# Patch embedding, attention and a two-of-eight routed expert layer

A Trainium2 kernel in raw Bass, and a series of changes to it. Each change is traced through the code, then its result is given.

Five tiles of tokens are embedded on PE while ACT squares the inputs for the first normalisation and GpSimd or the Vector engine adds the squares; attention, a second normalisation and routing follow in three groups of tiles. The expert weights arrive as 64 pieces, eight per expert, through the seven slots of `stage`: SP loads a piece, ACT copies its high half in `high_parts` and counts it in `hi_done`, and GpSimd or the Vector engine writes the remainder in `take_rest` and counts it in `split_pool` or `split_vec`, which frees the slot for the piece seven later. The expert loop runs three steps per chunk of rows: PE products, `silu` on ACT, `gate` on the Vector engine, and a transpose back through PE. ACT and the Vector engine go on taking pieces inside that loop, and PE calls `wait_split` before it starts each expert. Each engine runs its own instruction stream, and the semaphores order the streams against each other.

## The inputs

The reference program's inputs, by name, type and shape:

~~~text
x: float32 [64, 4, 96, 96]
L0_tok_ln1_g: float32 [4096]
L0_tok_ln1_b: float32 [4096]
L0_tok_W_proj: float32 [4096, 192]
L0_tok_b_proj: float32 [192]
L0_tok_ln2_g: float32 [192]
L0_tok_ln2_b: float32 [192]
L0_attn_theta: float32 [96]
L0_attn_W_combine: float32 [192, 96]
L0_ffn_router_w: float32 [8, 192]
L0_ffn_Wg: float32 [8, 768, 192]
L0_ffn_Wu: float32 [8, 768, 192]
L0_ffn_Wd: float32 [8, 192, 768]
~~~

## The kernel

This version passes the check below. Parts that the changes do not touch are left out, as marked.

~~~python
import math
from contextlib import ExitStack
import concourse.bass as bass
from concourse import mybir
def vit_tower(nc, x, ln1_g, ln1_b, w_proj, b_proj, ln2_g, ln2_b, theta, w_comb, router,
              w_exp, out, slot_x):
    f32 = mybir.dt.float32
    f16 = mybir.dt.float16
    bf16 = mybir.dt.bfloat16
    i32 = mybir.dt.int32
    u32 = mybir.dt.uint32
    ALU = mybir.AluOpType
    ACT = mybir.ActivationFunctionType
    AX = mybir.AxisListType.X
    TILES, P, KT, TOKX = x.shape
    TOK = TOKX - 1
    ONE_Q = TOK // 32 * 32
    D = w_proj.shape[1]
    D2 = D - P
    KD = KT * P
    SEQ = 9
    IMGS = TOK // SEQ
    SPARE = 128
    NTOK = out.shape[0] - SPARE
    LAST = NTOK - (TILES - 1) * TOK
    Q = theta.shape[0]
    HEADS = 12
    DK = Q // HEADS
    HB = 4
    HA = HEADS // HB
    DX = DK + 1
    E, _, EW = w_exp.shape
    HID = 768
    W2 = 2 * HID
    BLK = 256
    STEPS = HID // BLK
    HT = BLK // P
    CHUNK = P
    MORE = (2 * NTOK - 1) // CHUNK
    CHUNKS = E + MORE
    ROW = D + (P - D2) + 2
    NP = 8
    PW = EW // NP
    STAGES = 7
    NW = 8
    GROUPS = [(0, 2), (2, 4), (4, 5)]
    EPS = 1e-5
    BIG = 512.0
    MAGIC = 1.5 * 2.0 ** 23
    FULL_TURN = 6.283185
    TWO_PI_A = 6.28125
    TWO_PI_B = 2 * math.pi - TWO_PI_A
    RSQRT_SEED = float(0x5F1FFFF9)
    RSQRT_STEPS = ((0.703952253, 0.703952253 * 2.38924456), (0.5 * (1 + 3.2e-7), 1.5 * (1 + 3.2e-7)))
    EARLY = 4
    YB = 4
    PB = 4
    POOL_PIECES = 40
    X1 = 2
    def on_pool(n):
        return n < POOL_PIECES
    def splits_of(n, pool):
        return sum(on_pool(i) == pool for i in range(n + 1))
    def splits(n):
        return splits_of(n, on_pool(n))
    def spread(ap, dim, n):
        shape = list(ap.shape)
        shape[dim] = n
        return ap.broadcast_to(shape)
    ctx = ExitStack()
    with ctx:
        def sb(name, shape, dt=f32):
            return ctx.enter_context(nc.sbuf_tensor(name, shape, dt))
        def sem(name):
            return ctx.enter_context(nc.semaphore(name))
        experts = sb("experts", [P, E * EW])
        flat = experts[:, :]
        hi_w = flat.bitcast(f16)
        lo_w = flat.bitcast(bf16)
        at = EARLY * EW
        gw = flat[:, at:at + KT * (D + 1)].rearrange("p (k d) -> p k d", k=KT)
        at += KT * (D + 1)
        xbuf = flat[:, at:at + 2 * KT * TOKX].rearrange("p (b k t) -> p b k t", b=2, k=KT)
        at += 2 * KT * TOKX
        GS = 4
        NG = KT // GS
# ... lines 87 to 90 left out
        def carve(size, dt=f32):
            nonlocal at
            at += size
            assert at <= E * EW
            return flat[:, at - size:at].bitcast(dt)
# ... lines 96 to 147 left out
        QAB = TILES * 2 * HEADS * 4 * DK // 2
        PRB = HB * HA * TOK
        ANG = 2 * 3 * TOK + 2 * Q
# ... lines 151 to 153 left out
        def probs(t):
            return probs2[t % 2].rearrange("p (b a t) -> p b a t", b=HB, a=HA)
# ... lines 156 to 159 left out
        def ssq(t):
            return ssq3 if t == 2 else ssq2[:, t % 2]
        turns = shared[:, QAB + PRB + 2 * 3 * TOK:QAB + PRB + 2 * 3 * TOK + 2 * Q]
        xnT = shared[:, QAB + PRB:QAB + PRB + 2 * 3 * TOK].rearrange("p (k t n) -> p k t n", k=2, t=3)
        TP = TOK + 1
# ... lines 165 to 182 left out
        HALF = E // 2
# ... lines 184 to 197 left out
        def reuse_shared(words, dt=f32):
            nonlocal at2
            at2 += words
            assert at2 <= QAB + PRB + ANG
            return shared[:, at2 - words:at2].bitcast(dt)
# ... lines 203 to 212 left out
        PARTS = 2 * D
# ... lines 214 to 217 left out
        def picks(c):
            return picks3[:, c % PB] if c % PB < 3 else picks1
        BANK = 512
        ps = ctx.enter_context(nc.psum_tensor("ps", [P, 8 * BANK], f32))
        def pcol(b, off, n, rows=P):
            return ps[0:rows, b * BANK + off:b * BANK + off + n]
        Y_BANKS = (3, 6)
        ps_qT = pcol(7, 0, BANK).bitcast(f16)
        def emb_at(t):
            return t * 256
        def ssq_at(t):
            return (7 * BANK + 400 if t < 2 else t // 2 * BANK + 500) + t
        def in_group(g, off, n, rows):
            return ps[0:rows, g * BANK + off:g * BANK + off + n]
        LOGITS = BANK - 2 * E
        def in_bank(g, off, width, n):
            return ps[0:TOK, g * BANK:g * BANK + n * 256].rearrange("p (t c) -> p t c", c=256)[:, :, off:off + width]
        SCRATCH = 468
        def scratch(g, n, off=0):
            return ps[0:TOK, g * BANK + SCRATCH + off:g * BANK + SCRATCH + off + n]
# ... lines 238 to 313 left out
        N_CONSTS = 7 * 16
        KC = KT // NW
        NSTEP = CHUNKS * STEPS
        def vec_ssq(t):
            return t % 2 == 1
        def wait_added(eng, t, j):
            if t < 0 or j < 1:
                return
            eng.wait_ge(sq_used_vec if vec_ssq(t) else sq_used_pool, (NG - 1) * (t // 2) + j)
        def wait_x(eng, t, j):
            if t == 0:
                eng.wait_ge(x0_in[j], 16)
            elif t == 1:
                eng.wait_ge(x1_in[j * X1 // NW], 16)
            else:
                eng.wait_ge(x_in[t % 2], 16 * (t // 2))
        def wait_split(eng, n):
            for pool in (True, False):
                if count := splits_of(n, pool):
                    eng.wait_ge(split_pool if pool else split_vec, count)
        def wait_rows(eng, c):
            d = c - E
            eng.wait_ge(xc_in[d % 4], 16 * (d // 4 + 1))
        def take_rest(eng, ops, n):
            e, j = divmod(n, NP)
            to = 2 * e * EW + j * PW
            eng.wait_ge(hi_done, n + 1)
            ops.tensor_tensor(lo_w[:, to + EW:to + EW + PW], stage[:, n % STAGES, :], hi_w[:, to:to + PW],
                              ALU.subtract).then_inc(split_pool if on_pool(n) else split_vec, 1)
        block = ctx.enter_context(nc.Block())
        @block.sync
        def _(sp):
            def load_x(t):
                if t >= 2:
                    sp.wait_ge(tok_done, t - 1)
                    sp.wait_ge(sq_ready, NG * (t - 1))
                sp.dma_start(xbuf[:, t % 2], x[t]).then_inc(x_in[t % 2], 16)
            def load_w(j):
                ks = slice(j * KC, (j + 1) * KC)
                sp.dma_start(wraw[:, ks, :], wsrc[:, ks, :]).then_inc(w_in[j], 16)
            def load_pieces(n0, n1):
                for n in range(n0, n1):
                    e, j = divmod(n, NP)
                    k = n % STAGES
                    if n >= STAGES:
                        sp.wait_ge(split_pool if on_pool(n - STAGES) else split_vec, splits(n - STAGES))
                    sp.dma_start(stage[:, k, :], w_exp[e, :, j * PW:(j + 1) * PW]).then_inc(stage_in[k], 16)
            sp.dma_start(gcol[:, :], ln1_g).then_inc(gain_in, 16)
            sp.dma_start(bcol[:, :], ln1_b).then_inc(bias_in, 16)
            wsrc = w_proj.rearrange("(p k) d -> p k d", p=P)
            load_w(0)
            for j in range(NW):
                if j == 0:
                    sp.dma_start(xbuf[:, 0, 0:KC, :], x[0, :, 0:KC, :]).then_inc(x0_in[0], 16)
                    load_w(1)
                else:
                    ks = slice(j * KC, (j + 1) * KC)
                    if j + 1 < NW:
                        load_w(j + 1)
                    sp.dma_start(xbuf[:, 0, ks, :], x[0, :, ks, :]).then_inc(x0_in[j], 16)
            sp.wait_ge(x0_in[5], 16)
            for j in range(X1):
                ks = slice(j * KT // X1, (j + 1) * KT // X1)
                sp.dma_start(xbuf[:, 1, ks, :], x[1, :, ks, :]).then_inc(x1_in[j], 16)
            for dst, src in ((theta_b, theta), (bproj_b, b_proj), (ln2g_b, ln2_g), (ln2b_b, ln2_b)):
                sp.dma_start(dst[:, :], spread(src.rearrange("(o n) -> o n", o=1), 0, P)).then_inc(consts_in, 16)
            sp.dma_start(wcomb[:, :], w_comb).then_inc(consts_in, 16)
            sp.dma_start(rt1[:, :], router[0:P, :]).then_inc(consts_in, 16)
            sp.dma_start(rt2[:, :], router[P:D, :]).then_inc(consts_in, 16)
            load_pieces(0, 5)
            load_x(2)
            load_pieces(5, 9)
            load_x(3)
            load_pieces(9, 12)
            load_x(4)
            load_pieces(12, 16)
            sp.wait_ge(pool_consts, 1)
            slots = slot_x.rearrange("(c p) w -> p c w", p=CHUNK)[:, E:CHUNKS, :]
            sp.dma_start(slots[:, :, 0:ROW], spread(blank[:, :].rearrange("p (o w) -> p o w", o=1), 1, MORE)).then_inc(blank_out, 16)
            sp.dma_start(out[NTOK:NTOK + SPARE, :], blank[0:SPARE, 0:D]).then_inc(blank_out, 16)
            load_pieces(16, 20)
            sp.wait_ge(blank_out, 32)
            sp.dma_start(slots[:, :, ROW - 2:ROW - 1].bitcast(i32), spare_row[:, :].rearrange("p (c o) -> p c o", o=1),
                         allow_slow_non_contiguous=True).then_inc(blank_out, 16)
            load_pieces(20, 44)
            sp.wait_ge(xn_ready, len(GROUPS))
            for a, n, rows in ((0, TILES - 1, TOK), (TILES - 1, 1, LAST)):
                sp.dma_start(out[a * TOK:a * TOK + n * rows, :].rearrange("(t p) d -> p t d", p=rows),
                             h1[0:rows, a:a + n, :]).then_inc(out_base, 16)
            load_pieces(44, NP * E)
            sp.wait_ge(scattered, 16 * 2 * TILES)
            for c in range(E, CHUNKS):
                d = c - E
                if d >= 4:
                    sp.wait_ge(y_out[(c - 4) % YB], 16 * ((c - 4) // YB + 1))
                sp.dma_start(xc[:, d % 4, :], slot_x[c * CHUNK:(c + 1) * CHUNK, :]).then_inc(xc_in[d % 4], 16)
            for j in range(YB):
                sp.wait_ge(y_out[j], 16 * (CHUNKS // YB))
        @block.gpsimd
        def _(pool):
            steps = [0]
            def link(ins):
                steps[0] += 1
                ins.then_inc(pchain, 1)
                pool.wait_ge(pchain, steps[0])
# ... lines 419 to 440 left out
            def square_adds(t):
                acc = ssq(t)
                for j in range(1, NG):
                    added = (NG - 1) * (t // 2) + j
                    pool.wait_ge(sq_ready, NG * t + j + 1)
                    g.tensor_tensor(acc, acc, sq[:, ((NG - 1) * t + j) % 2], ALU.add).then_inc(sq_used_pool, 1)
                    pool.wait_ge(sq_used_pool, added)
                g.tensor_tensor(acc[:, 0:2], acc[:, 0:2], acc[:, 2:4], ALU.add).then_inc(ssq_ready_pool, 1)
            def rests(n0, n1):
                for n in range(n0, n1):
                    if on_pool(n):
                        take_rest(pool, g, n)
            def low_parts(gr):
                t0, t1 = GROUPS[gr]
                pool.wait_ge(parts_high, gr + 1)
                g.tensor_tensor(parts[0:TOK, t0:t1, D:P + P], xs[0:TOK, t0:t1, 0, P:D], parts[0:TOK, t0:t1, P:D], ALU.subtract)
                g.tensor_tensor(parts[0:TOK, t0:t1, P + P:], xs[0:TOK, t0:t1, 0, 0:P], parts[0:TOK, t0:t1, 0:P],
                                ALU.subtract).then_inc(parts_ready, 1)
            pool.wait_ge(gw_ready, NW // 2)
            square_adds(0)
            rests(0, 5)
            g.tensor_copy(c_iota[:, :, :], c_iota_i[:, :, :])
            g.tensor_copy(home[:, :], home_i[:, :])
            link(g.tensor_copy(away[:, :], away_i[:, :]))
            square_adds(2)
            rests(5, 14)
            square_adds(4)
            for t in range(TILES):
                for k in range(2):
                    g.iota(xs[:, t, k, ROW - 2:ROW - 1].bitcast(i32), pattern=[[0, 1]], base=t * TOK, channel_multiplier=1)
            rests(14, 32)
            low_parts(0)
            rests(32, 35)
            low_parts(1)
            rests(35, 37)
            low_parts(2)
            rests(37, POOL_PIECES)
            pool.wait_ge(hot_ready, 1)
            pool.wait_ge(place_ready, 1)
            g.tensor_tensor(meta[0:TOK, :, :, 0], spread(row_no[0:TOK, :].rearrange("p (t o) -> p t o", o=1), 2, E),
                            place[0:TOK, 0:TILES, :], ALU.subtract)
            pool.wait_ge(share_ready, 1)
            link(g.tensor_tensor(wsel[0:TOK, 1, :], wsel[0:TOK, 0, :], gexp[0:TOK, :], ALU.mult))
            for k in range(2):
                last = g.tensor_tensor(wboth[0:TOK, k], hot[0:TOK, k], spread(wsel[0:TOK, k, :].rearrange("p (t o) -> p t o", o=1), 2, E), ALU.mult)
            link(last)
            link(g.tensor_tensor(wboth[0:TOK, 2], wboth[0:TOK, 0], wboth[0:TOK, 1], ALU.add))
            link(g.tensor_copy(meta[0:TOK, :, :, 1], wboth[0:TOK, 2]))
            link(g.tensor_tensor(wboth[0:TOK, 0], wboth[0:TOK, 2], meta[0:TOK, :, :, 1], ALU.subtract))
            g.tensor_scalar(meta[0:TOK, :, :, 2], wboth[0:TOK, 0], 4096.0, None, ALU.mult).then_inc(meta_ready, 1)
            def over(w):
                return spread(w.rearrange("p (o e) -> p o e", o=1), 1, TILES)
            link(g.tensor_scalar(full[:, :], place[:, TILES, :], 1.0 / CHUNK, -1.0 / CHUNK - 0.5 + 0.5 / CHUNK, ALU.mult, ALU.add))
            link(g.tensor_scalar(full[:, :], full[:, :], MAGIC, None, ALU.add))
            more, ends = cum[:, 0, HALF:], cum[:, 1, HALF:]
            link(g.tensor_scalar(base[:, :], full[:, :], MAGIC, 0.0, ALU.subtract, ALU.max))
            link(g.tensor_copy(more, base[:, :]))
            link(g.tensor_tensor(ends, more, cum[:, 0, HALF - 1:HALF - 1 + E], ALU.add))
            link(g.tensor_tensor(more, ends, cum[:, 1, HALF - 2:HALF - 2 + E], ALU.add))
            link(g.tensor_tensor(ends, more, cum[:, 0, HALF - 4:HALF - 4 + E], ALU.add))
            g.tensor_tensor(cmp[:, :, :], c_iota[:, :, :], spread(cum[:, 1:2, HALF:], 1, MORE), ALU.subtract)
            link(g.tensor_tensor(base[:, :], ends, base[:, :], ALU.subtract))
            g.tensor_scalar(cmp[:, :, :], cmp[:, :, :], 0.0, None, ALU.is_ge)
            link(g.tensor_scalar(base[:, :], base[:, :], float(CHUNK), None, ALU.mult))
            g.tensor_tensor(cmp[:, :, 0:4], cmp[:, :, 0:4], cmp[:, :, 4:8], ALU.add)
# ... lines 506 to 528 left out
            def scatter_rows(n0, n1):
                for n in range(n0, n1):
                    t, k = divmod(n, 2)
                    rows = TOK if t < TILES - 1 else LAST
                    pool.indirect_dma_start(
                        out=slot_x, out_offset=bass.IndirectOffsetOnAxis(ap=posi[0:rows, k, t:t + 1], axis=0),
                        in_=xs[0:rows, t, k, :], in_offset=None).then_inc(scattered, 16)
            def add_out(c):
                pool.wait_ge(y_ready, c + 1)
                if c < E:
                    rows = slot_row[:, c:c + 1]
                else:
                    wait_rows(pool, c)
                    rows = xc[:, (c - E) % 4, ROW - 2:ROW - 1].bitcast(u32)
# ... lines 543 to 562 left out
        def _(sc):
            a = nc.scalar
            def squares(t, j0, j1):
                for j in range(j0, j1):
                    wait_x(sc, t, j * GS // KC)
                    if j == 0 and t >= 2:
                        if t > 2:
                            sc.wait_ge(ssq_done, 5 - t)
                        else:
                            sc.wait_ge(csum_ready, 1)
                    if j > 2:
                        wait_added(sc, t, j - 2)
                    elif j > 0:
                        wait_added(sc, t - 1, j + NG - 3)
                    dst = ssq(t) if j == 0 else sq[:, ((NG - 1) * t + j) % 2]
                    a.activation(dst, xbuf[:, t % 2, j * GS:(j + 1) * GS, 0:TOK], ACT.Square).then_inc(sq_ready, 1)
            def high_parts(n0, n1):
                for n in range(n0, n1):
                    e, j = divmod(n, NP)
                    to = 2 * e * EW + j * PW
                    if n == NP * 2:
                        sc.wait_ge(csum_ready, 1)
                    if n == NP * EARLY:
                        sc.wait_ge(tok_done, TILES)
                        sc.wait_ge(ssq_done, TILES)
                        sc.wait_ge(blank_out, 48)
                        sc.wait_ge(vec_consts, 1)
                    sc.wait_ge(stage_in[n % STAGES], 16 * (n // STAGES + 1))
                    a.copy(hi_w[:, to:to + PW], stage[:, n % STAGES, :]).then_inc(hi_done, 1)
            def cosine_of(gr):
                t0, t1 = GROUPS[gr]
                n = t1 - t0
                sc.wait_ge(angle_ready, gr + 2)
                a.activation(in_group(gr, n * Q, n * Q, TOK), in_group(gr, 0, n * Q, TOK), ACT.Sin,
                             bias=halfpi[0:TOK, 0:1], scale=-FULL_TURN).then_inc(cos_ready, 1)
                sc.wait_ge(halves_ready, gr + 1)
                both = qhl[0:TOK, 0:n].rearrange("p t h l d -> p (t h) l d")
                one, two = (qab[0:TOK, side, t0:t1].rearrange("p t h r d -> p (t h) r d") for side in range(2))
                a.copy(one.rearrange("p h (o l) d -> p h o (l d)", o=2),
                       spread(both.rearrange("p h (o l) d -> p h o (l d)", o=1), 2, 2))
                for l in range(2):
                    last = a.copy(two[:, :, 2 * l:2 * l + 2, :], spread(both[:, :, l:l + 1, :], 2, 2))
                last.then_inc(qab_ready, n)
            def turned(t):
                sc.wait_ge(qT_done, t + 1)
                a.copy(qabT[:, :, 0:TOK], ps_qT[:, 0:2 * HA * TP].rearrange("p (g t) -> p g t", t=TP)[:, :, 0:TOK]).then_inc(qT_ready, 1)
            def attend(t):
                sc.wait_ge(scores_done, t + 1)
                if t >= 2:
                    sc.wait_ge(pv_done, t - 1)
                elif t == 1:
                    sc.wait_ge(c_bcast, 1)
                a.activation(probs(t)[0:TOK].rearrange("p b a t -> p b (a t)"),
                             ps[0:TOK, 3 * BANK:7 * BANK].rearrange("p (b n) -> p b n", b=HB)[:, :, 0:HA * TOK],
                             ACT.Exp, scale=DK ** -0.5).then_inc(probs_ready, 1)
            def outputs(g):
                t0, t1 = GROUPS[g]
                n = t1 - t0
                sc.wait_ge(oT_done, g + 1)
                if g:
                    sc.wait_ge(proj_done, g)
                a.copy(oT[:, 0:n, :], in_group(g, 0, n * TOK, Q).rearrange("p (t c) -> p t c", t=n)).then_inc(oT_ready, 1)
            def rows(g):
                t0, t1 = GROUPS[g]
                n = t1 - t0
                sc.wait_ge(xn_ready, g + 1)
                sc.wait_ge(xnT_done, g + 1)
                if g:
                    sc.wait_ge(logits_done, g)
                a.copy(xnT[:, 0, 0:n, :], in_group(g, 0, n * TOK, P).rearrange("p (t c) -> p t c", t=n))
                a.copy(xnT[0:D2, 1, 0:n, :], in_group(g, 2 * TOK, n * TOK, D2).rearrange("p (t c) -> p t c", t=n)).then_inc(xnT_ready, 1)
                a.copy(parts[0:TOK, t0:t1, 0:D], xs[0:TOK, t0:t1, 0, 0:D]).then_inc(parts_high, 1)
            def both_choices(g):
                t0, t1 = GROUPS[g]
                for k in range(2):
                    if k:
                        a.copy(xs[0:TOK, t0:t1, k, 0:D], xs[0:TOK, t0:t1, 0, 0:D])
                    last = a.copy(xs[0:TOK, t0:t1, k, D:ROW - 2], xs[0:TOK, t0:t1, 0, P:D])
                last.then_inc(xs_ready, 1)
            def table(n, func):
                a.activation(junk[:, n:n + 1], halfpi[:, 0:1], func)
            def scaled(j):
                sc.wait_ge(w_in[j], 16)
                for k in range(j * KC, (j + 1) * KC):
                    last = a.activation(gw[:, k, 0:D], wraw[:, k, :], ACT.Copy, scale=gcol[:, k:k + 1])
                last.then_inc(gw_scaled, 1)
            sc.wait_ge(gain_in, 16)
            sc.wait_ge(pool_consts, 1)
            table(0, ACT.Square)
            for j in range(1, NW, 2):
                scaled(j)
                squares(0, j // 2, j // 2 + 1)
            sc.wait_ge(tok_done, 1)
            a.copy(c1_row, ps[ONE_Q:TOKX, emb_at(0):emb_at(0) + D]).then_inc(c1_ready, 1)
            squares(0, NW // 2, NW)
            squares(1, 0, 4)
            for j in range(4, NG):
                high_parts(j - 4, j - 3)
                squares(1, j, j + 1)
            high_parts(4, 5)
            turn = ps[0:TOK, 4 * BANK:4 * BANK + Q]
            sc.wait_ge(angle_ready, 1)
            a.activation(turn, turn, ACT.Abs).then_inc(abs_done, 1)
            sc.wait_ge(abs_done, 1)
            a.activation(ctheta[0:TOK, :], turn, ACT.Sin, bias=halfpi[0:TOK, 0:1], scale=-1.0).then_inc(cos_ready, 1)
            squares(2, 0, 4)
            for j in range(4, NG):
                high_parts(1 + j, 2 + j)
                squares(2, j, j + 1)
            squares(3, 0, 2)
            high_parts(9, 10)
            squares(3, 2, 3)
            cosine_of(0)
            squares(3, 3, NG)
            high_parts(10, 13)
            squares(4, 0, 2)
            table(1, ACT.Exp)
            high_parts(13, 14)
            squares(4, 2, 3)
            high_parts(14, 15)
            turned(0)
            squares(4, 3, 4)
            attend(0)
            turned(1)
            squares(4, 4, 5)
            high_parts(15, 16)
            squares(4, 5, 6)
            attend(1)
            squares(4, 6, 7)
            high_parts(16, 17)
            squares(4, 7, NG)
            table(2, ACT.Sin)
            high_parts(17, 19)
            cosine_of(1)
            table(3, ACT.Exp)
            high_parts(19, 20)
            turned(2)
            high_parts(20, 21)
            attend(2)
            turned(3)
            outputs(0)
            high_parts(21, 22)
            attend(3)
            table(4, ACT.Sin)
            high_parts(22, 25)
            cosine_of(2)
            table(5, ACT.Exp)
            high_parts(25, 27)
            turned(4)
            high_parts(27, 28)
            attend(4)
            outputs(1)
            high_parts(28, 32)
            rows(0)
            high_parts(32, 35)
            both_choices(0)
            outputs(2)
            high_parts(35, 36)
            rows(1)
            high_parts(36, 39)
            rows(2)
            high_parts(39, 40)
            both_choices(1)
            sc.wait_ge(gap_ready, 1)
            a.activation(gexp[0:TOK, :], gap[0:TOK, :], ACT.Exp).then_inc(gexp_ready, 1)
            high_parts(40, 41)
            def silu(n):
                sc.wait_ge(gu_done, n + 1)
                if n >= 2:
                    sc.wait_ge(hid_ready, n - 1)
                a.activation(act[:, n % 2, :], pcol(n % 3, 0, BLK), ACT.Silu).then_inc(act_ready, 1)
            def hidden_high(n):
                sc.wait_ge(hidT_done, n + 1)
                a.copy(hh[:, n % 2], pcol(4 + n % 2, 0, BLK).rearrange("p (h t) -> p h t", h=HT)).then_inc(hh_ready, 1)
            def rows_high(c):
                sc.wait_ge(xcT_done, c + 1)
                a.copy(x1h[:, c % 2], pcol(7, 0, 2 * CHUNK).rearrange("p (k t) -> p k t", k=2)).then_inc(xh_ready, 1)
                if c < E:
                    a.copy(x1l[:, c % 2, :], pcol(7, 2 * CHUNK, CHUNK)).then_inc(xcT_ready, 1)
            def finish(c):
                sc.wait_ge(down_done, c + 1)
                if c < E:
                    sc.wait_ge(meta_read, c + 1)
                    w = slot_w[:, 0, c:c + 1]
                else:
                    wait_rows(sc, c)
                    w = xc[:, (c - E) % 4, ROW - 1:ROW]
                if c >= YB:
                    sc.wait_ge(y_out[c % YB], 16 * (c // YB))
                a.activation(yc[:, c % YB, :], pcol(Y_BANKS[c % 2], 0, D), ACT.Copy, scale=w).then_inc(y_ready, 1)
            rows_high(0)
            high_parts(41, 43)
            high = 43
            for n in range(NSTEP):
                c, r = divmod(n, STEPS)
                silu(n)
                if n >= 1:
                    hidden_high(n - 1)
                if r == 1 and c + 1 < CHUNKS:
                    rows_high(c + 1)
                if r == 2 and c:
                    finish(c - 1)
                for _ in range(2 if n < 2 else 1):
                    if high < NP * E:
                        high_parts(high, high + 1)
                        high += 1
                if n == 2:
                    both_choices(2)
            hidden_high(NSTEP - 1)
            finish(CHUNKS - 1)
        @block.vector
        def _(dve):
            v = nc.vector
            steps = [0]
            def link(ins):
                steps[0] += 1
                ins.then_inc(vchain, 1)
                dve.wait_ge(vchain, steps[0])
            def rests(n0, n1):
                for n in range(n0, n1):
                    take_rest(dve, v, n)
            def rsqrt(g, vv, times=1.0):
                t0, t1 = GROUPS[g]
                n = t1 - t0
                w = scratch(g, n, 3 * n)
                at, y = rsi[0:TOK, t0:t1].bitcast(f32), rs[0:TOK, t0:t1]
                link(v.tensor_scalar(rsi[0:TOK, t0:t1], vv.bitcast(i32), -0.5, RSQRT_SEED, ALU.mult, ALU.add))
                for k, (less, more) in enumerate(RSQRT_STEPS):
                    end = times if k else 1.0
                    link(v.tensor_tensor(w, at, vv, ALU.mult))
                    link(v.scalar_tensor_tensor(w, w, -less * end, at, ALU.mult, ALU.mult))
                    link(v.scalar_tensor_tensor(y, w, more * end, at, ALU.add, ALU.mult))
                    at = y
            def spreads(g, src, times=1.0):
# ... lines 797 to 809 left out
            def normalize(g, dst, src, times=1.0):
                spreads(g, src, times)
                for t in range(*GROUPS[g]):
                    d = dst(t)
                    last = v.tensor_scalar(d, src(t)[:, 0:d.shape[1]], mv[0:TOK, t, 0:1], rs[0:TOK, t:t + 1], ALU.subtract, ALU.mult)
                return last
            def reduce_angle(y, k):
                whole, left = y
                link(v.tensor_scalar(whole, left, 1 / (2 * math.pi), MAGIC, ALU.mult, ALU.add))
                link(v.tensor_scalar(k, whole, MAGIC, None, ALU.subtract))
                link(v.scalar_tensor_tensor(left, k, -TWO_PI_A, left, ALU.mult, ALU.add))
                v.scalar_tensor_tensor(left, k, -TWO_PI_B, left, ALU.mult, ALU.add).then_inc(angle_ready, 1)
            def gains(j):
                dve.wait_ge(w_in[j], 16)
                ks = slice(j * KC, (j + 1) * KC)
                v.tensor_tensor(gw[:, ks, 0:D], wraw[:, ks, :], spread(gcol[:, ks].rearrange("p (k o) -> p k o", o=1), 2, D),
                                ALU.mult).then_inc(gw_ready, 1)
            def bias_sum(j):
                for k in range(j * KC, (j + 1) * KC):
                    acc = pcol(6, k % 2 * D, D)
                    if k < 2:
                        ins = v.tensor_scalar(acc, wraw[:, k, :], bcol[:, k:k + 1], None, ALU.mult)
                    else:
                        dve.wait_ge(csum_step, k - 1)
                        ins = v.scalar_tensor_tensor(acc if k < KT - 1 else csum, wraw[:, k, :], bcol[:, k:k + 1], acc, ALU.mult, ALU.add)
                    ins.then_inc(csum_step, 1)
            dve.wait_ge(gain_in, 16)
# ... lines 837 to 869 left out
            def square_adds(t):
                total = pcol(2, 0, GS * TOK).rearrange("p (k t) -> p k t", k=GS)
                acc = ssq(t)
                for j in range(1, NG):
                    term = sq[:, ((NG - 1) * t + j) % 2]
                    dve.wait_ge(sq_ready, NG * t + j + 1)
                    ins = v.tensor_tensor(total if j < NG - 1 else acc, acc if j == 1 else total, term, ALU.add)
                    ins.then_inc(sq_used_vec, 1)
                    wait_added(dve, t, j)
# ... lines 879 to 897 left out
            def front(g):
# ... lines 899 to 931 left out
                link(v.tensor_tensor(q, cosq, row(ctheta), ALU.mult))
                high, low = (qhl[0:TOK, 0:n, :, l, :].rearrange("p t h d -> p (t h) d") for l in range(2))
                qs = angles.rearrange("p (h d) -> p h d", d=DK)
                if g:
                    dve.wait_ge(qab_ready, t0)
                link(v.tensor_copy(high, qs))
                v.tensor_tensor(low, qs, high, ALU.subtract).then_inc(halves_ready, 1)
                v.tensor_copy(qx[0:TOK, t0:t1, :, 0:DK], q.rearrange("p t (h d) -> p t h d", d=DK)).then_inc(q_ready, 1)
            def normed(g):
                t0, t1 = GROUPS[g]
                n = t1 - t0
                dve.wait_ge(proj_done, g + 1)
                link(v.tensor_tensor(h1[0:TOK, t0:t1, :], h0[0:TOK, t0:t1, :],
                                     in_group(g, 0, n * 256, TOK).rearrange("p (t c) -> p t c", c=256)[:, :, 0:D], ALU.add))
                normalize(g, lambda t: xs[0:TOK, t, 0, 0:D], lambda t: h1[0:TOK, t, :]).then_inc(xn_ready, 1)
# ... lines 947 to 978 left out
            def pick(c, val_c):
                if c >= PB:
                    dve.wait_ge(xcT_done, c - PB + 3)
                v.tensor_tensor(picks(c)[0:TOK], spread(slot1[0:TOK, :].rearrange("p (o c) -> p o c", o=1), 1, TILES),
                                spread(val_c, 2, CHUNK), ALU.is_equal).then_inc(picks_ready, 1)
# ... lines 984 to 997 left out
            def gate(n):
                dve.wait_ge(act_ready, n + 1)
                if n >= 2:
                    dve.wait_ge(hidT_done, n - 1)
                v.tensor_tensor(hid[:, n % 2, :], act[:, n % 2, :], pcol(n % 3, BLK, BLK), ALU.mult).then_inc(hid_ready, 1)
            def hidden_low(n):
                dve.wait_ge(hh_ready, n + 1)
                v.tensor_tensor(hl[:, n % 2], pcol(4 + n % 2, 0, BLK).rearrange("p (h t) -> p h t", h=HT), hh[:, n % 2],
                                ALU.subtract).then_inc(hidT_ready, 1)
            def rows_low(c):
                dve.wait_ge(xh_ready, c + 1)
                v.tensor_tensor(x1l[:, c % 2, :], pcol(7, 0, CHUNK), x1h[:, c % 2, 0, :], ALU.subtract)
                v.tensor_tensor(x1h[D2:P, c % 2, 1, :], ps[D2:P, 7 * BANK + CHUNK:7 * BANK + 2 * CHUNK], x1h[D2:P, c % 2, 1, :],
                                ALU.subtract).then_inc(xcT_ready, 1)
            def slot_facts(c):
                dve.wait_ge(xcT_done, c + 3)
                dve.wait_ge(xcT_ready, c + 3)
                facts = pcol(7, 3 * CHUNK, 3)
                v.tensor_scalar(slot_row[:, c:c + 1], facts[:, 0:1], spare_id[:, 0:1], None, ALU.add)
                link(v.tensor_copy(slot_w[:, 1, c:c + 1], facts[:, 1:2]))
                v.scalar_tensor_tensor(slot_w[:, 0, c:c + 1], facts[:, 2:3], 1.0 / 4096, slot_w[:, 1, c:c + 1], ALU.mult, ALU.add).then_inc(meta_read, 1)
            rests(POOL_PIECES, POOL_PIECES + 2)
            rest = POOL_PIECES + 2
            for n in range(NSTEP):
                c, r = divmod(n, STEPS)
                gate(n)
                if n >= 1:
                    hidden_low(n - 1)
                if r == 1 and E <= c + 1 < CHUNKS:
                    rows_low(c + 1)
                if r == 1 and c + 2 < E:
                    pick(c + 2, slot_val[0:TOK, :, c + 2:c + 3])
                if r == 2 and 1 <= c <= E:
                    slot_facts(c - 1)
                for _ in range(2 if n < 2 else 1):
                    if rest < NP * E:
                        rests(rest, rest + 1)
                        rest += 1
            hidden_low(NSTEP - 1)
        @block.tensor
        def _(pe):
            mm = nc.tensor.matmul
            tr = nc.tensor.transpose
            def embed(t, k0, k1):
                m = TOKX if t == 0 else TOK
                dst = ps[0:m, emb_at(t):emb_at(t) + D + 1]
                for k in range(k0, k1):
                    if k % KC == 0 and (t < 2 or k == 0):
                        wait_x(pe, t, k // KC)
                        if t == 0:
                            pe.wait_ge(gw_scaled if k // KC % 2 else gw_ready, k // KC // 2 + 1)
                    last = mm(dst, xbuf[:, t % 2, k, 0:m], gw[:, k, :], start=k == 0, stop=k == KT - 1)
                if k1 == KT:
                    last.then_inc(tok_done, 1)
            def square_sum(t):
                if vec_ssq(t):
                    wait_added(pe, t, NG - 1)
                else:
                    pe.wait_ge(ssq_ready_pool, t // 2 + 1)
                terms = GS if vec_ssq(t) else 2
                for i in range(terms):
                    last = mm(ps[0:TOK, ssq_at(t):ssq_at(t) + 1], ssq(t)[:, i, :], share[:, :], start=i == 0, stop=i == terms - 1)
                last.then_inc(ssq_done, 1)
            def turn_queries(t):
                pe.wait_ge(qab_ready, t + 1)
                if t >= 1:
# ... lines 1064 to 1090 left out
            def turn_outputs(g):
                t0, t1 = GROUPS[g]
                pe.wait_ge(o_ready, g + 1)
                for i in range(t1 - t0):
                    last = tr(in_group(g, i * TOK, TOK, Q), o[0:TOK, i, :], ident[0:TOK, 0:TOK])
                last.then_inc(oT_done, 1)
            def project(g):
                t0, t1 = GROUPS[g]
                pe.wait_ge(oT_ready, g + 1)
                for i in range(t1 - t0):
                    last = mm(in_group(g, i * 256, D, TOK), oT[:, i, :], wcomb[:, :], start=True, stop=True)
                last.then_inc(proj_done, 1)
            def turn_normed(g):
                t0, t1 = GROUPS[g]
                pe.wait_ge(xn_ready, g + 1)
                for i in range(t1 - t0):
                    tr(in_group(g, i * TOK, TOK, P), xs[0:TOK, t0 + i, 0, 0:P], ident[0:TOK, 0:TOK])
                    last = tr(in_group(g, (2 + i) * TOK, TOK, D2), xs[0:TOK, t0 + i, 0, P:D], ident[0:TOK, 0:TOK])
                last.then_inc(xnT_done, 1)
            def route(g):
                t0, t1 = GROUPS[g]
                pe.wait_ge(xnT_ready, g + 1)
                for i in range(t1 - t0):
                    mm(in_group(g, LOGITS + i * E, E, TOK), xnT[:, 0, i, :], rt1[:, :], start=True, stop=False)
                    last = mm(in_group(g, LOGITS + i * E, E, TOK), xnT[0:D2, 1, i, :], rt2[:, :], start=False, stop=True)
                last.then_inc(logits_done, 1)
# ... lines 1117 to 1169 left out
            def seat(c):
                for t in range(TILES):
                    rows = TOK if t < TILES - 1 else LAST
                    mm(pcol(7, 3 * CHUNK, 3), picks(c)[0:rows, t, :], meta[0:rows, t, c, :], start=t == 0, stop=t == TILES - 1)
            def turn_rows(c):
# ... lines 1175 to 1181 left out
                if c < E:
                    pe.wait_ge(picks_ready, c + 1)
                    pe.wait_ge(parts_ready, len(GROUPS))
                    for part_n in range(3):
                        for t in range(TILES):
                            rows = TOK if t < TILES - 1 else LAST
                            last = mm(pcol(7, part_n * CHUNK, CHUNK), parts[0:rows, t, part_n * P:(part_n + 1) * P], picks(c)[0:rows, t, :],
                                      start=t == 0, stop=t == TILES - 1)
                    last.then_inc(xcT_done, 1)
                else:
                    wait_rows(pe, c)
                    d = c - E
# ... lines 1194 to 1198 left out
            TOP = 8 ** MORE - 1
            def offset(c):
                return c * 2 * EW if c < E else pe.snap(offs[c % 2], min_val=0, max_val=(E - 1) * 2 * EW)
            def part_w(which, off, col, n):
                w = hi_w if which == 0 else lo_w
                if isinstance(off, int):
                    at = off + which * EW + col
                    return w[:, at:at + n]
                return w[:, bass.ds(off + (which * EW + col), n)]
# ... lines 1208 to 1218 left out
            def turn_hidden(n):
                pe.wait_ge(hid_ready, n + 1)
                if n >= 2:
                    pe.wait_ge(hidT_ready, n - 1)
                for h in range(HT):
                    last = tr(pcol(4 + n % 2, h * P, P), hid[:, n % 2, h * P:(h + 1) * P], ident[:, :])
                last.then_inc(hidT_done, 1)
# ... lines 1226 to 1240 left out
            for n in range(NSTEP):
                c, r = divmod(n, STEPS)
                if r == 0:
                    if c < E:
                        wait_split(pe, NP * (c + 1) - 1)
                    if c == E:
                        pe.wait_ge(word_ready, 1)
# ... lines 1248 to 1262 left out
def kernel(x, L0_tok_ln1_g, L0_tok_ln1_b, L0_tok_W_proj, L0_tok_b_proj, L0_tok_ln2_g, L0_tok_ln2_b,
# ... lines 1264 to 1267 left out
    P, PATCH, SEQ, IMGS, TILES, BLK = 128, 32, 9, 13, 5, 256
    x = np.asarray(x)
    B, C, H, W = x.shape
    tok = x.reshape(B, C, H // PATCH, PATCH, W // PATCH, PATCH).transpose(0, 2, 4, 3, 5, 1).reshape(B * SEQ, -1)
    K = tok.shape[1]
    KT = K // P
    TOK = IMGS * SEQ
# ... lines 1275 to 1279 left out
    E, HID, D = Wg.shape
# ... lines 1281 to 1294 left out
    args = [nc.dram_tensor(k, a.shape, mybir.dt.from_np(a.dtype), kind="ExternalInput").ap() for k, a in ins.items()]
    n_tok = B * SEQ
    chunks = E + (2 * n_tok - 1) // P
    args.append(nc.dram_tensor("out", (n_tok + 128, D), mybir.dt.float32, kind="ExternalOutput").ap())
    args.append(nc.dram_tensor("slot_x", (chunks * P, 2 * P + 2), mybir.dt.float32, kind="Internal").ap())
# ... lines 1300 to 1303 left out
~~~

## The check

Each version is built for the chip and then run in the instruction-level simulator with its race detector on. The run must end, and the outputs must be finite and agree with the reference within bounds. A version can fail by a data race (a PSUM bank conflict among them), a semaphore race, a deadlock, NaN or inf, wrong values, a read of memory that it has not written, or a refusal by the build. The simulator fills memory that was never written with NaN and refuses most reads of bytes that still belong to an earlier tile.

## Change 1, to the kernel above

~~~diff
--- before.py
+++ after.py
@@ -55,7 +55,7 @@
     EARLY = 4
     YB = 4
     PB = 4
-    POOL_PIECES = 40
+    POOL_PIECES = 42
     X1 = 2
     def on_pool(n):
         return n < POOL_PIECES
@@ -382,9 +382,9 @@
             sp.dma_start(rt2[:, :], router[P:D, :]).then_inc(consts_in, 16)
             load_pieces(0, 5)
             load_x(2)
-            load_pieces(5, 9)
+            load_pieces(5, 8)
             load_x(3)
-            load_pieces(9, 12)
+            load_pieces(8, 12)
             load_x(4)
             load_pieces(12, 16)
             sp.wait_ge(pool_consts, 1)
~~~

The change assigns pieces 40 and 41 to GpSimd instead of the Vector engine, and loads piece 8 after `load_x(3)`. Two things are to be checked: whether the Pool's `hi_done` wait for piece 41 can be met before its `meta` work, and whether each `hi_done` wait of the Vector engine's `rests` is met without a `meta_read` that the same stream signals later.

`take_rest` for piece 41 waits for `hi_done >= 42`. ACT copies piece 41 in `high_parts(41, 43)`, behind `rows_high(0)` and its `xcT_done >= 1`. The printed waits of `turn_rows(0)` are `picks_ready` and `parts_ready`, and the Pool has raised `parts_ready` three times before `rests(37, POOL_PIECES)`. Neither is the Pool's `meta_ready`, so nothing printed holds this wait up.

The Vector engine now begins with `rests(42, 44)` and `rest = 44`. It takes two pieces in each of steps 0 and 1, then 48, 49 and 50 in steps 2, 3 and 4. ACT's schedule is unchanged: 43 to 46 in steps 0 and 1, then 47, 48 and 49 in steps 2 to 4, and 50 in step 5.

In ACT's step 5 (`c` = 1, `r` = 2), `finish(0)` stands ahead of piece 50 and waits for `meta_read >= 1`. `slot_facts(0)` raises that in the Vector engine's step 5, behind piece 50 of step 4. The Vector engine waits for `hi_done` 51 with 50 raised, ACT waits for `meta_read` 1 with 0 raised, and each increment lies behind the other's wait: deadlock.

Verdict: it deadlocks.

Result: the version deadlocked.

~~~text
DeadlockException: Deadlock detected!
simulate(): machine quiescent with 8 timeline(s) still parked — deadlock:
  Core 0: DVE waits for ACT, ACT waits for DVE.
  Core 0: DVE is stuck at I-1973 (TensorTensor, kernel.py:341): hi_done (Sem130) is 50 and must be >= 51. ACT I-1014 (TensorCopy, kernel.py:591) would add 1, but comes 1 instruction after I-1012, where ACT is stuck; 13 more instructions would add to it.
  Core 0: ACT is stuck at I-1012 (Activation, kernel.py:752): meta_read (Sem179) is 0 and must be >= 1. DVE I-1984 (TensorScalarPtr, kernel.py:1018) would add 1, but comes 7 instructions after I-1973, where DVE is stuck; 7 more instructions would add to it.
[cut]
~~~

## Change 2, to the kernel above

~~~diff
--- before.py
+++ after.py
@@ -468,13 +468,13 @@
             for t in range(TILES):
                 for k in range(2):
                     g.iota(xs[:, t, k, ROW - 2:ROW - 1].bitcast(i32), pattern=[[0, 1]], base=t * TOK, channel_multiplier=1)
-            rests(14, 32)
+            rests(14, 34)
             low_parts(0)
-            rests(32, 35)
+            rests(34, 37)
             low_parts(1)
-            rests(35, 37)
+            rests(37, 39)
             low_parts(2)
-            rests(37, POOL_PIECES)
+            rests(39, POOL_PIECES)
             pool.wait_ge(hot_ready, 1)
             pool.wait_ge(place_ready, 1)
             g.tensor_tensor(meta[0:TOK, :, :, 0], spread(row_no[0:TOK, :].rearrange("p (t o) -> p t o", o=1), 2, E),
@@ -655,11 +655,10 @@
             sc.wait_ge(tok_done, 1)
             a.copy(c1_row, ps[ONE_Q:TOKX, emb_at(0):emb_at(0) + D]).then_inc(c1_ready, 1)
             squares(0, NW // 2, NW)
-            squares(1, 0, 4)
-            for j in range(4, NG):
-                high_parts(j - 4, j - 3)
+            squares(1, 0, 3)
+            for j in range(3, NG):
                 squares(1, j, j + 1)
-            high_parts(4, 5)
+                high_parts(j - 3, j - 2)
             turn = ps[0:TOK, 4 * BANK:4 * BANK + Q]
             sc.wait_ge(angle_ready, 1)
             a.activation(turn, turn, ACT.Abs).then_inc(abs_done, 1)
~~~

The change moves some of the Pool's `rests` ahead of its `low_parts` calls and rewrites the Scalar engine's loop around `squares(1, ...)`. Two things are to be checked: whether the rewritten loop keeps `squares` and `high_parts` in an order that satisfies `wait_added` and `hi_done`, and whether the pieces now split before each `low_parts` need no `high_parts` call that depends on that `low_parts`.

With `NG` = 8, the old lines issue squares 0 to 3, piece 0, square 4, piece 1, and so on to square 7, piece 4. The new loop issues square 3, piece 0, square 4, piece 1, up to square 7, piece 4, after squares 0 to 2. The two sequences are the same instruction by instruction. `wait_added(sc, t, j - 2)` still asks for the addition of the square two back, and pieces 0 to 4 still raise `hi_done` from 1 to 5 in order for `rests(0, 5)`.

`low_parts(0)` waits for `rows(0)`. Pieces 32 and 33, now before it, come from `high_parts(32, 35)`, and their loads wait for the splits of 25 and 26. Before `low_parts(1)` the Pool needs pieces 35 and 36, from `high_parts(35, 36)` and from `high_parts(36, 39)` after `rows(1)`. Before `low_parts(2)` it needs 37 and 38, copied ahead of `rows(2)`. The loads of 35 to 38 wait for splits 28 to 31, all inside `rests(14, 34)`. `low_parts` raises only `parts_ready`, which `turn_rows` awaits at three, a count that needs `rows(2)`, and which no `high_parts` call awaits, so every copy can proceed.

Verdict: it passes the check.

Result: the version passed the check.

## Change 3, to the kernel above

~~~diff
--- before.py
+++ after.py
@@ -762,10 +762,9 @@
                     rows_high(c + 1)
                 if r == 2 and c:
                     finish(c - 1)
-                for _ in range(2 if n < 2 else 1):
-                    if high < NP * E:
-                        high_parts(high, high + 1)
-                        high += 1
+                if high < NP * E:
+                    high_parts(high, high + 1)
+                    high += 1
                 if n == 2:
                     both_choices(2)
             hidden_high(NSTEP - 1)
@@ -1029,10 +1028,9 @@
                     pick(c + 2, slot_val[0:TOK, :, c + 2:c + 3])
                 if r == 2 and 1 <= c <= E:
                     slot_facts(c - 1)
-                for _ in range(2 if n < 2 else 1):
-                    if rest < NP * E:
-                        rests(rest, rest + 1)
-                        rest += 1
+                if rest < NP * E:
+                    rests(rest, rest + 1)
+                    rest += 1
             hidden_low(NSTEP - 1)
         @block.tensor
         def _(pe):
~~~

The change makes the Scalar and Vector engines each handle one piece in every step of the expert loop, including the first two. Two things are to be checked: whether `high_parts` raises `hi_done` for each piece before `rests` holds up a step that it needs, and whether the pieces of each expert are split before any `gate` that depends on the PE passing `wait_split` for that expert.

ACT enters the loop with pieces 0 to 42 copied and copies 43 + n in step n. The Vector engine has taken 40 and 41 and takes 42 + n in step n, which needs `hi_done >= 43 + n`. ACT raises that in step n − 1, or before the loop for n = 0. `finish(0)` in ACT's step 5 needs `slot_facts(0)`, which the Vector engine reaches after piece 46 of step 4, and ACT copied 46 in step 3. This place holds.

PE calls `wait_split(pe, NP * (c + 1) - 1)` at step 3c, and piece 8c + 7 is split in step 8c − 35. Expert 6 needs piece 55 at step 18, and it is split in step 13. Expert 7 needs piece 63 at step 21, and it is split in step 21 itself, behind `gate(21)`.

`gate(21)` waits for `act_ready >= 22`. `silu(21)`, which raises it, waits for `gu_done >= 22`. PE's step 21 products read expert 7's weights and stand behind `split_vec >= 24`. Pieces 40 to 62 give 23, and the last increment is behind `gate(21)`: deadlock.

Verdict: it deadlocks.

Result: the version deadlocked.

~~~text
DeadlockException: Deadlock detected!
simulate(): machine quiescent with 5 timeline(s) still parked — deadlock:
  Core 0: DVE waits for ACT, ACT waits for PE, PE waits for DVE.
  Core 0: DVE is stuck at I-2123 (EventSemaphore, just before kernel.py:1001): act_ready (Sem190) is 21 and must be >= 22. ACT I-1146 (Activation, kernel.py:733) would add 1, but comes 1 instruction after I-1145, where ACT is stuck; 26 more instructions would add to it.
  Core 0: ACT is stuck at I-1145 (EventSemaphore, just before kernel.py:733): gu_done (Sem189) is 21 and must be >= 22. PE I-3305 (Matmult, kernel.py:1216) would add 1, but comes 5 instructions after I-3300, where PE is stuck; 26 more instructions would add to it.
[cut]
~~~

## Change 4, to the kernel above

~~~diff
--- before.py
+++ after.py
@@ -665,27 +665,25 @@
             a.activation(turn, turn, ACT.Abs).then_inc(abs_done, 1)
             sc.wait_ge(abs_done, 1)
             a.activation(ctheta[0:TOK, :], turn, ACT.Sin, bias=halfpi[0:TOK, 0:1], scale=-1.0).then_inc(cos_ready, 1)
-            squares(2, 0, 4)
-            for j in range(4, NG):
-                high_parts(1 + j, 2 + j)
+            for j in range(NG):
                 squares(2, j, j + 1)
-            squares(3, 0, 2)
-            high_parts(9, 10)
-            squares(3, 2, 3)
+                if j < 7:
+                    high_parts(5 + j, 6 + j)
+            squares(3, 0, 3)
             cosine_of(0)
             squares(3, 3, NG)
-            high_parts(10, 13)
+            high_parts(12, 14)
             squares(4, 0, 2)
             table(1, ACT.Exp)
-            high_parts(13, 14)
+            high_parts(14, 16)
             squares(4, 2, 3)
-            high_parts(14, 15)
+            high_parts(16, 17)
             turned(0)
             squares(4, 3, 4)
             attend(0)
             turned(1)
             squares(4, 4, 5)
-            high_parts(15, 16)
+            high_parts(17, 18)
             squares(4, 5, 6)
             attend(1)
             squares(4, 6, 7)
~~~

The change interleaves `high_parts` with `squares(2, ...)` one for one and takes several pieces earlier, up to `squares(4, 4, 5)`. Two things are to be checked: whether pieces 9 to 11 can reach `stage` while `squares(2, ...)` is still under way, and whether the `high_parts` ranges of the whole Scalar stream cover each piece exactly once, so that `hi_done` counts pieces as `take_rest` assumes.

`load_pieces(5, 9)` and `load_pieces(9, 12)` stand before `load_x(4)`, the first SP step that needs `sq_ready >= 24` and so the whole of `squares(2, ...)`. `load_x(3)` needs `sq_ready >= 16`. The loads of pieces 9, 10 and 11 wait for the splits of 2, 3 and 4, made in `rests(0, 5)` ahead of `square_adds(2)`. These pieces reach `stage` in time.

The new lines copy pieces 5 to 17, and `high_parts(17, 18)` brings `hi_done` to 18. The untouched lines below still hold `high_parts(16, 17)` and `high_parts(17, 19)`, so 16 and 17 are copied twice and `hi_done` runs two ahead.

The Pool enters `rests(14, 32)` after `square_adds(4)`, whose last term waits for `sq_ready >= 40`, raised by `squares(4, 7, NG)`. The second copy of 17 follows that square. For piece 17 `take_rest` asks for `hi_done >= 18`, already met, and reads columns of `hi_w` that this copy writes: a data race. Piece 18 is also wrong, since the second copy of 16 meets its `hi_done >= 19`, but the Pool takes 17 first.

Verdict: it fails with a data race.

Result: the version failed with a data race.

~~~text
RaceCondition: Single-core race (core 0)
READ(experts) without proper synchronization with prior op WRITE(experts) which is Activation instruction #90, but this READ is only synchronized with Activation instructions through #88.
Prior Instruction I-841 : ACT TensorCopy wait:S[stage_in3]>=48 out=[dt.float16@experts_set+17424:[[67584, 128], [1, 528]]] in=[dt.float32@stage_set+1584:[[3696, 128], [1, 528]]]  update:S[hi_done]++1
Current Instruction I-393 :  PL TensorTensor wait:S[hi_done]>=18 out=[dt.bfloat16@experts_set+21648:[[67584, 128], [1, 528]]] in=[dt.float32@stage_set+1584:[[3696, 128], [1, 528]], dt.float16@experts_set+17424:[[67584, 128], [1, 528]]] op=AluOpType.subtract  update:S[split_pool]++1
~~~
